# A change to a kernel

A Trainium2 kernel in raw Bass. Each change is traced through the code before it is run; then its result is given, and at the end why.

## The reference

~~~python
import numpy as np
import jax
import jax.numpy as jnp
def _softmax(x, axis=-1):
    return jax.nn.softmax(x, axis=axis)
def _gelu(x):
    return jax.nn.gelu(x, approximate=True)
def _silu(x):
    return jax.nn.silu(x)
def _sigmoid(x):
    return jax.nn.sigmoid(x)
def _layernorm(x, axis=-1, eps=1e-05):
    m = jnp.mean(x, axis=axis, keepdims=True)
    v = jnp.var(x, axis=axis, keepdims=True)
    return (x - m) / jnp.sqrt(v + eps)
def _scatter_add(tgt, idx, src, axis=0):
    return tgt.at[idx].add(src)
def _segment_sum(src, seg, n):
    return jax.ops.segment_sum(src, seg, n)
kernel_name = 'mk_gnn_ffn_d1_gnn_r8_111f4b'
def setup_inputs(seed: int=0):
    np.random.seed(seed)
    _w = jnp.asarray
    def _rec_inputs():
        import jax
        import jax.numpy as jnp
        _gk = jax.random.key(seed)
        x = -8.776e-05 + 1 * jax.random.normal(jax.random.fold_in(_gk, 1), (1250, 512), jnp.float32)
        src = jax.random.randint(jax.random.fold_in(_gk, 2), (20000,), 0, 1250, jnp.int32)
        dst = jnp.minimum((1250 * jax.random.uniform(jax.random.fold_in(_gk, 3), (20000,)) ** 2.0).astype(jnp.int32), 9999)
        _o = jnp.argsort(dst, stable=True)
        src = src[_o]
        dst = dst[_o]
        edge_attr_512 = 2.93046e-05 + 1.00006 * jax.random.normal(jax.random.fold_in(_gk, 11), (20000, 512), jnp.float32)
        return (x, src, dst, edge_attr_512)
    x, src, dst, edge_attr_512 = _rec_inputs()
    def _L0_gnn_setup():
        import jax, jax.numpy as jnp
        import numpy as np
        N, E, D = (1250, 20000, 512)
        BN_EPS = 1e-05
        key = jax.random.key(seed)
        k = jax.random.split(key, 6)
        x = jax.random.normal(k[0], (N, D), dtype=jnp.float32)
        edge_index = jax.random.randint(k[1], (2, E), 0, N, dtype=jnp.int32)
        edge_attr = jax.random.normal(k[2], (E, D), dtype=jnp.float32)
        W1 = jax.random.normal(k[3], (D, D), dtype=jnp.float32) * 0.02
        b1 = jnp.zeros((D,), dtype=jnp.float32)
        W2 = jax.random.normal(k[4], (D, D), dtype=jnp.float32) * 0.02
        b2 = jnp.zeros((D,), dtype=jnp.float32)
        gamma = jnp.ones((D,), dtype=jnp.float32)
        beta = jnp.zeros((D,), dtype=jnp.float32)
        return {'x': x, 'edge_index': edge_index, 'edge_attr': edge_attr, 'W1': W1, 'b1': b1, 'W2': W2, 'b2': b2, 'gamma': gamma, 'beta': beta}
    _L0_gnn_all = _L0_gnn_setup()
    _L0_gnn_in = {k: v for k, v in _L0_gnn_all.items() if k in ('W1', 'b1', 'W2', 'b2', 'gamma', 'beta')}
    del _L0_gnn_all
    def _L0_ffn_setup():
        import jax, jax.numpy as jnp
        import numpy as np
        B, S, D, H, E, K = (2, 256, 512, 1024, 8, 2)
        def _moe(x, router_w, w_gate, w_up, w_down):
            bsz, seq, d = x.shape
            flat = x.reshape(-1, d)
            logits = flat @ router_w.T
            topk_vals, topk_idx = jax.lax.top_k(logits, K)
            topk_w = jax.nn.softmax(topk_vals, axis=-1)
            s = flat.shape[0]
            dense_w = jnp.zeros((s, E), dtype=flat.dtype).at[jnp.arange(s)[:, None], topk_idx].add(topk_w)
            g = jnp.einsum('sd,edh->esh', flat, w_gate)
            u = jnp.einsum('sd,edh->esh', flat, w_up)
            y = jnp.einsum('esh,ehd->esd', jax.nn.silu(g) * u, w_down)
            out = jnp.einsum('esd,se->sd', y, dense_w)
            return out.reshape(bsz, seq, d)
        key = jax.random.key(seed)
        k1, k2, k3, k4, k5 = jax.random.split(key, 5)
        return {'x': jax.random.normal(k1, (B, S, D), dtype=jnp.float32), 'router_w': jax.random.normal(k2, (E, D), dtype=jnp.float32) * D ** (-0.5), 'w_gate': jax.random.normal(k3, (E, D, H), dtype=jnp.float32) * D ** (-0.5), 'w_up': jax.random.normal(k4, (E, D, H), dtype=jnp.float32) * D ** (-0.5), 'w_down': jax.random.normal(k5, (E, H, D), dtype=jnp.float32) * H ** (-0.5)}
    _L0_ffn_all = _L0_ffn_setup()
    _L0_ffn_in = {k: v for k, v in _L0_ffn_all.items() if k in ('router_w', 'w_gate', 'w_up', 'w_down')}
    del _L0_ffn_all
    return {'x': x, 'src': src, 'dst': dst, 'edge_attr_512': edge_attr_512, 'L0_gnn_W1': _L0_gnn_in['W1'], 'L0_gnn_b1': _L0_gnn_in['b1'], 'L0_gnn_W2': _L0_gnn_in['W2'], 'L0_gnn_b2': _L0_gnn_in['b2'], 'L0_gnn_gamma': _L0_gnn_in['gamma'], 'L0_gnn_beta': _L0_gnn_in['beta'], 'L0_ffn_router_w': _L0_ffn_in['router_w'], 'L0_ffn_w_gate': _L0_ffn_in['w_gate'], 'L0_ffn_w_up': _L0_ffn_in['w_up'], 'L0_ffn_w_down': _L0_ffn_in['w_down']}
def reference(x, src, dst, edge_attr_512, L0_gnn_W1, L0_gnn_b1, L0_gnn_W2, L0_gnn_b2, L0_gnn_gamma, L0_gnn_beta, L0_ffn_router_w, L0_ffn_w_gate, L0_ffn_w_up, L0_ffn_w_down):
    import jax
    import jax.numpy as jnp
    def _L0_gnn_ref(x, edge_index, edge_attr, W1, b1, W2, b2, gamma, beta):
        import jax, jax.numpy as jnp
        import numpy as np
        N, E, D = (1250, 20000, 512)
        BN_EPS = 1e-05
        src, dst = (edge_index[0], edge_index[1])
        msg = jax.nn.relu(x[src] + edge_attr)
        agg = jax.ops.segment_sum(msg, dst, num_segments=x.shape[0])
        h = x + agg
        h = jax.nn.relu(h @ W1 + b1) @ W2 + b2
        h = x + h
        mean = h.mean(axis=0)
        var = h.var(axis=0)
        h = (h - mean) * jax.lax.rsqrt(var + BN_EPS) * gamma + beta
        return h
    def _L0_ffn_ref(x, router_w, w_gate, w_up, w_down):
        import jax, jax.numpy as jnp
        import numpy as np
        B, S, D, H, E, K = (2, 256, 512, 1024, 8, 2)
        def _moe(x, router_w, w_gate, w_up, w_down):
            bsz, seq, d = x.shape
            flat = x.reshape(-1, d)
            logits = flat @ router_w.T
            topk_vals, topk_idx = jax.lax.top_k(logits, K)
            topk_w = jax.nn.softmax(topk_vals, axis=-1)
            s = flat.shape[0]
            dense_w = jnp.zeros((s, E), dtype=flat.dtype).at[jnp.arange(s)[:, None], topk_idx].add(topk_w)
            g = jnp.einsum('sd,edh->esh', flat, w_gate)
            u = jnp.einsum('sd,edh->esh', flat, w_up)
            y = jnp.einsum('esh,ehd->esd', jax.nn.silu(g) * u, w_down)
            out = jnp.einsum('esd,se->sd', y, dense_w)
            return out.reshape(bsz, seq, d)
        return _moe(x, router_w, w_gate, w_up, w_down)
    edge_index = jnp.stack([src, dst])
    x = x + _L0_gnn_ref(_layernorm(x, axis=-1), edge_index, edge_attr_512, L0_gnn_W1, L0_gnn_b1, L0_gnn_W2, L0_gnn_b2, L0_gnn_gamma, L0_gnn_beta)
    x = x + _L0_ffn_ref(_layernorm(x, axis=-1)[None], L0_ffn_router_w, L0_ffn_w_gate, L0_ffn_w_up, L0_ffn_w_down)[0]
    return x
_drawn_inputs = setup_inputs
def setup_inputs(seed=0):
    import zlib
    import numpy as np
    out = dict(_drawn_inputs(seed))
    spreads = {'L0_gnn_b1': (0.0, 0.497),
     'L0_gnn_b2': (0.0, 0.8),
     'L0_gnn_gamma': (1.0, 0.2),
     'L0_gnn_beta': (0.0, 0.1)}
    factors = {}
    for name, (base, spread) in spreads.items():
        noise = np.random.default_rng([zlib.crc32(name.encode()), seed]).standard_normal(out[name].shape)
        drawn = base * np.exp(spread * noise) if base else spread * noise
        out[name] = jnp.asarray(drawn.astype(out[name].dtype))
    for name, factor in factors.items():
        out[name] = (out[name] * factor).astype(out[name].dtype)
    return out
~~~

## The kernel

This version passes the check below. Parts that the changes do not touch are left out, as marked.

~~~python
from contextlib import ExitStack
import concourse.bass as bass
from concourse import mybir
F32 = mybir.dt.float32
F32R = mybir.dt.float32r
F16 = mybir.dt.float16
I32 = mybir.dt.int32
ALU = mybir.AluOpType
ACT = mybir.ActivationFunctionType
AX = mybir.AxisListType
P = 128
BANK = 512
EPS = 1e-5
FAR = -3.0e38
def gnn_moe_program(nc, x, src, dst, edge_attr, W1, b1, W2, b2, gamma, beta,
                    router_w, w_gate, w_up, w_down, out):
    N, D = x.shape
    E = src.shape[0]
    NX, _, H = w_gate.shape
    NT = -(-N // P)
    LASTN = N - (NT - 1) * P
    NP = NT * P
    KD, KH = D // P, H // P
    J = 4
# ... lines 25 to 31 left out
    SLOTS = (2 * N + NX * P) // P
    SURE = -(-2 * N // P)
    CHUNKS = [(0, BANK), (BANK, BANK), (2 * BANK, NP - 2 * BANK)]
# ... lines 35 to 45 left out
    X2_DVE = range(HALF, HALF + 3)
    X2T_ACT = (0, 1, 2, 3, 6, 8)
    X2T_DVE = [c for c in range(NT) if c not in X2T_ACT]
    RROWS = 8
# ... lines 50 to 56 stand in the diff
        def sem(name):
            return ctx.enter_context(nc.semaphore(name))
        KB = 1024
        base = -(-nc.sbuf_base // 64) * 64
        O_XN, O_AGG, O_RAW, O_G = 20 * KB, 40 * KB, 60 * KB, 84 * KB
        ctx.enter_context(nc.sbuf_tensor("arena", [P, 188 * KB + 64], mybir.dt.uint8))
        def at(name, offset, shape, dt=F32):
            return nc.alloc_sbuf_tensor_at(name, [P, *shape], dt, offset=base + offset)
        x_sb = at("x_sb", 0, [NT, D])
        xn = at("xn", O_XN, [NT, D])
        rT_h, rT_l = (at(f"rT_{c}", O_XN + i * 2 * KB, [KD, P], F32R) for i, c in enumerate("hl"))
        hid = at("hid", O_XN + 4 * KB, [H])
        hidT_h, hidT_l = (at(f"hidT_{c}", O_XN + (8 + 4 * i) * KB, [KH, P], F32R) for i, c in enumerate("hl"))
        row_cur = at("row_cur", O_XN + 16 * KB, [D])
        xnT = at("xnT", O_XN, [NT, KD, P])
        agg = at("agg", O_AGG, [NT, D])
        oT = at("oT", O_AGG, [KD, NP])
        rows = at("rows", O_AGG, [RROWS, D])
        raw = at("raw", O_RAW, [SRING, PIECE])
        u32 = raw[:, 2, 0:2 * BANK].rearrange("p (r n) -> p r n", r=2)
        ea = at("ea", O_G, [RING, J, D])
        xg = at("xg", O_G + 40 * KB, [RING, J, D])
        hT_h, hT_l = (at(f"hT_{c}", O_G + i * 20 * KB, [KD, NP], F32R) for i, c in enumerate("hl"))
        uT_h, uT_l = (at(f"uT_{c}", O_G + (40 + 16 * i) * KB, [2, KD, BANK], F32R) for i, c in enumerate("hl"))
        ids_i = nc.alloc_sbuf_tensor_at("ids_i", [NSTEP, 2, STEP], I32, offset=base + O_G + 80 * KB)
        ids_f = nc.alloc_sbuf_tensor_at("ids_f", [NSTEP, 2, STEP], F32, offset=base + O_G + 84 * KB)
        node_i = at("node_i", O_G + 88 * KB, [NP], I32)
        W1_h, W2_h, W2_l = (at(n, O_G + (80 + 8 * i) * KB, [KD, D], F32R)
                            for i, n in enumerate(("W1_h", "W2_h", "W2_l")))
# ... lines 86 to 97 stand in the diff
        ones = sb("ones", [P, P], F16)
        node = sb("node", [P, NP], F16)
        onehot = sb("onehot", [P, J, P])
        tok_i = sb("tok_i", [P, NT], I32)
        tok = sb("tok", [P, NT])
        valid = sb("valid", [P, NT])
# ... lines 104 to 108 left out
        srcT = sb("srcT", [P, NSTEP, J], I32)
        idx = sb("idx", [P, RING, J], I32)
        span = sb("span", [NSTEP, 2])
        span_i = sb("span_i", [1, 2, NSTEP], I32)
        span_f = sb("span_f", [1, 2, NSTEP])
        span_v = sb("span_v", [1, 2, NSTEP], I32)
# ... lines 115 to 121 left out
        em8_i = sb("em8_i", [P, NX], I32)
# ... lines 123 to 129 left out
        M = sb("M", [P, NT, NX], F16)
        cnt = sb("cnt", [P, NX])
        v12 = sb("v12", [P, 2, NT])
        i12 = sb("i12", [P, 2, NT])
        w12 = sb("w12", [P, 2, NT])
        wt = sb("wt", [P, 3, NT])
        cnt_i = sb("cnt_i", [P, 2, NX], I32)
# ... lines 137 to 151 stand in the diff
        s_const, s_padx, s_padids, s_zero, s_fill = sems("s_const s_padx s_padids s_zero s_fill")
        s_xin = [sem(f"s_xin{g}") for g in range(len(GROUPS))]
        s_var, s_std, s_shift, s_xna, s_xnv, s_xnd = sems("s_var s_std s_shift s_xna s_xnv s_xnd")
        s_agg0, s_xnt, s_xntc = sems("s_agg0 s_xnt s_xntc")
        s_ids, s_idf, s_span, s_tps, s_idx, s_spanv = sems("s_ids s_idf s_span s_tps s_idx s_spanv")
        s_vec, s_w12, s_w12h, s_w12l, s_dve = sems("s_vec s_w12 s_w12h s_w12l s_dve")
        s_ea = [sem(f"s_ea{r}") for r in range(RING)]
        s_xg = [sem(f"s_xg{r}") for r in range(RING)]
        s_idxc, s_idxr, s_sum, s_msg, s_step = sems("s_idxc s_idxr s_sum s_msg s_step")
        s_hot, s_seg, s_acc, s_agg = sems("s_hot s_seg s_acc s_agg")
        s_tr, s_trh, s_trl = sems("s_tr s_trh s_trl")
        s_l1, s_u, s_uh, s_ul, s_l2, s_l2c = sems("s_l1 s_u s_uh s_ul s_l2 s_l2c")
        s_bvar, s_bstd, s_bsc, s_bna, s_bnd = sems("s_bvar s_bstd s_bsc s_bna s_bnd")
        s_oTt, s_x1, s_var2, s_std2, s_shift2 = sems("s_oTt s_x1 s_var2 s_std2 s_shift2")
        s_x2a, s_x2v, s_x2d = sems("s_x2a s_x2v s_x2d")
        s_x2t, s_x2ca, s_x2cv, s_log = sems("s_x2t s_x2ca s_x2cv s_log")
        s_d, s_ex, s_M, s_rank = sems("s_d s_ex s_M s_rank")
        s_tab, s_hotr, s_slot, s_sloti = sems("s_tab s_hotr s_slot s_sloti")
        s_rows, s_rrdy, s_rcur, s_rt, s_rh, s_rl = sems("s_rows s_rrdy s_rcur s_rt s_rh s_rl")
# ... lines 171 to 179 stand in the diff
        def row_tile(n):
            return nc.s_assert_within(n, 0, SLOTS, skip_runtime_bounds_check_because="at most SLOTS tiles")
        def normed(engine, g, b):
            engine.wait_ge(s_xna, g + 1)
            engine.wait_ge(s_xnv, b - (g + 1))
        @block.sync
        def _(sp):
            for g, (a, b) in enumerate(GROUPS):
                if b < NT:
                    sp.dma_start(x_sb[:, a:b, :], xrows(x, a, b)).then_inc(s_xin[g], 16)
                else:
                    sp.wait_ge(s_padx, 1)
                    sp.dma_start(x_sb[0:LASTN, NT - 1, :], x[(NT - 1) * P:N, :]).then_inc(s_xin[g], 16)
            sp.wait_ge(s_ids, 64)
            def load_edges(g, r):
                sp.dma_start(ea[:, r, :, :],
                             edge_attr[bass.ds(g * STEP, STEP), :].rearrange("(p j) d -> p j d", j=J)
                             ).then_inc(s_ea[r], 16)
            AHEAD = 2
            for r in range(RING):
                if r == AHEAD:
                    sp.wait_ge(s_xnd, 16 * len(GROUPS))
                load_edges(r, r)
            with sp.Fori(1, ROUNDS - 1) as i:
                for r in range(RING):
                    g = i * RING + r
                    sp.wait_ge(s_step, g - RING + 1)
                    load_edges(g, r)
            for r in range(RING):
                g = NSTEP - RING + r
                sp.wait_ge(s_step, g - RING + 1)
                if g < NFULL:
                    load_edges(g, r)
                else:
                    sp.dma_start(ea[0:TAILP, r, 0, :], edge_attr[g * STEP:E, :]).then_inc(s_ea[r], 16)
# ... lines 215 to 226 left out
            sp.wait_ge(s_w12l, 2)
            load_gu(0, 1)
            sp.wait_ge(s_ul, NC * KD)
            load_gu(0, 2)
            sp.wait_ge(s_l1, NC * KD)
            load_gu(0, 0)
            def rest(e):
                sp.wait_ge(s_gul, e * GUC + 1)
                load_gu(e, 3)
                for c in range(DC):
                    sp.wait_ge(s_gul, e * GUC + (c + 2))
                    load_dn(e, c)
            rest(0)
            with sp.Fori(1, NX) as e:
                sp.wait_ge(s_gul, e * GUC)
                load_gu(e, 0)
                for k in (1, 2):
# ... lines 244 to 254 stand in the diff
            pool.memset(before[:, :], 1.0).then_inc(s_zero, 1)
            pool.memset(ones[:, :], 1.0).then_inc(s_zero, 1)
            pool.memset(y_sb[:, :], 0.0).then_inc(s_zero, 1)
            pool.memset(slot_i[:, :], 0).then_inc(s_zero, 1)
            pool.wait_ge(s_zero, 3)
# ... lines 260 to 263 left out
            pool.iota(node_i[:, :], pattern=[[1, NP]], base=0, channel_multiplier=0).then_inc(s_const, 1)
            pool.iota(tok_i[:, :], pattern=[[P, NT]], base=0, channel_multiplier=1).then_inc(s_const, 1)
            pool.iota(em8_i[:, :], pattern=[[1, NX]], base=-NX, channel_multiplier=0).then_inc(s_const, 1)
            def gathers(g, count, r, parts=P, width=J):
                pool.tensor_copy(idx[:, r, :], srcT[:, bass.ds(g, 1), :].rearrange("p a j -> p (a j)")
                                 ).then_inc(s_idxc, 1)
                pool.wait_ge(s_idxc, count)
                pool.sem_inc(s_idxr, 1)
                for j in range(width):
                    pool.indirect_dma_start(xg[0:parts, r, j, :], None, xn_dram[:, :],
                                            bass.IndirectOffsetOnAxis(ap=idx[0:parts, r, j:j + 1], axis=0)
# ... lines 275 to 284 left out
            for r in range(RING):
                g = NSTEP - RING + r
                pool.wait_ge(s_sum, g - RING + 1)
                if g < NFULL:
                    gathers(g, g + 1, r)
                else:
# ... lines 291 to 310 stand in the diff
            for t, v in enumerate((src, dst)):
                act.dma_start(ids_i[0:NFULL, t, :], v[0:NFULL * STEP].rearrange("(g e) -> g e", e=STEP)
                              ).then_inc(s_ids, 16)
                act.dma_start(ids_i[NFULL:NSTEP, t, :].rearrange("g (p j) -> g p j", j=J)[:, 0:TAILP, 0:1],
# ... lines 315 to 320 left out
            for g, (a, b) in enumerate(GROUPS):
# ... lines 322 to 324 left out
                act.activation(xn[:, a, :], x_sb[:, a, :], ACT.Identity, bias=shift[:, a:a + 1],
                               scale=rstd[:, a:a + 1]).then_inc(s_xna, 1)
                normed(act, g, b)
                if b < NT:
                    act.dma_start(xrows(xn_dram, a, b), xn[:, a:b, :]).then_inc(s_xnd, 16)
                else:
                    act.dma_start(xn_dram[(NT - 1) * P:N, :], xn[0:LASTN, NT - 1, :]).then_inc(s_xnd, 16)
# ... lines 332 to 335 left out
            for g, (a, b) in enumerate(GROUPS):
                act.wait_ge(s_agg0, g + 1)
                for c in range(a, b):
                    act.wait_ge(s_xnt, c + 1)
                    act.copy(xnT[:, c, :, :], ps[:, 2 + c % 2, :].rearrange("p (k n) -> p k n", k=KD)
# ... lines 341 to 347 left out
                act.activation(ea[:, r, 0:width, :], ea[:, r, 0:width, :], ACT.Relu).then_inc(s_msg, 1)
            with act.Fori(0, ROUNDS - 1) as i:
                for r in range(RING):
                    relu(r, i * RING + (r + 1))
# ... lines 352 to 360 stand in the diff
                    act.copy(hT_h[:, :, c * P:(c + 1) * P],
                             ps[:, TURNED[c % 4], :].rearrange("p (k n) -> p k n", k=KD)).then_inc(s_trh, 1)
            aggregate_high(0, EARLY)
            for n, (lo, w) in enumerate(CHUNKS):
                for m in range(KD):
# ... lines 366 to 371 left out
                    act.activation(u32[:, i % 2, 0:w], ps[:, 5 + i % 2, 0:w], ACT.Relu,
# ... lines 373 to 389 left out
            def token(c):
                act.wait_ge(s_x2t, c + 1)
                act.copy(x2T[:, c % 4, :, :], ps[:, 3 + c % 4, :].rearrange("p (k n) -> p k n", k=KD)
                         ).then_inc(s_x2ca, 1)
            for half in (0, 1):
# ... lines 395 to 398 left out
                for c in range(a, b):
                    if c not in X2_DVE:
                        act.activation(xn[:, c, :], x_sb[:, c, :], ACT.Identity, bias=shift[:, c:c + 1],
                                       scale=rstd[:, c:c + 1]).then_inc(s_x2a, 1)
                act.wait_ge(s_x2a, b - half * len(X2_DVE))
                if half:
                    act.wait_ge(s_x2v, len(X2_DVE))
                act.dma_start(xrows(x2_dram, a, b), xn[:, a:b, :]).then_inc(s_x2d, 16)
# ... lines 407 to 412 stand in the diff
                r = (GUC + c) % SRING
                act.wait_ge(s_raw[r], 32 * (e * 2 + 2))
                act.copy(dn_h[c][:, :], raw[:, r, :]).then_inc(s_dnh, 1)
            def silu(n):
                act.wait_ge(s_gu, n * GUC + GUC)
                act.activation(hid[:, :], ps[:, 0:2, :].rearrange("p a b -> p (a b)"), ACT.Silu).then_inc(s_sig, 1)
            def rows_high(n):
                act.wait_ge(s_rt, n + 1)
                act.copy(rT_h[:, :, :], ps[:, 7, :].rearrange("p (k n) -> p k n", k=KD)).then_inc(s_rh, 1)
            def hidden_high(n):
                for half in (0, 1):
# ... lines 424 to 432 stand in the diff
            rows_high(0)
            silu(0)
            rows_high(1)
            part_dn(1, 0)
            act.wait_ge(s_tab, 1)
            last = act.value_load(last_i[0:1, 0:1], min_val=SURE - 1, max_val=SLOTS - 1)
            with act.Fori(0, last) as j:
# ... lines 440 to 442 left out
                changes = act.value_load(tile_v[0:1, 1, bass.ds(m, 1)], min_val=0, max_val=1)
                with act.If(changes):
                    e = act.value_load(tile_v[0:1, 0, bass.ds(m, 1)], min_val=0, max_val=NX - 1) + 1
                    for k in range(GUC - 1):
                        act.wait_ge(s_gu, m * GUC + (k + 1))
                        part_gu(k, e)
                silu(m)
                rows_high(n + 2)
# ... lines 451 to 457 stand in the diff
                    for c in range(DC):
# ... lines 459 to 467 stand in the diff
            def fresh(ins):
                chain[0] += 1
                ins.then_inc(s_dve, 1)
            def settled():
                dve.wait_ge(s_dve, chain[0])
            def link(ins):
                fresh(ins)
                settled()
            fresh(dve.memset(warm[:, :], 1.0))
            fresh(dve.memset(ids_i[:, 0, :], 0))
            settled()
            dve.memset(ids_i[:, 1, :], NOWHERE).then_inc(s_padids, 1)
            dve.memset(x_sb[:, NT - 1, :], 0.0).then_inc(s_padx, 1)
            fresh(dve.memset(first[:, :], 0.0))
            fresh(dve.memset(ps[:, 0, :], 0.0))
            settled()
            dve.sem_inc(s_acc, 1)
            dve.sem_inc(s_seg, J)
# ... lines 486 to 497 left out
            for g, (a, b) in enumerate(GROUPS):
# ... lines 499 to 505 left out
                for c in range(a + 1, b):
                    dve.tensor_scalar(xn[:, c, :], x_sb[:, c, :], rstd[:, c:c + 1], shift[:, c:c + 1],
                                      ALU.mult, ALU.add).then_inc(s_xnv, 1)
# ... lines 509 to 511 left out
            dve.tensor_reduce(span[:, 0:1], ids_f[:, 1, :], AX.X, ALU.min).then_inc(s_span, 1)
            dve.tensor_reduce(span[:, 1:2], ids_f[:, 1, :], AX.X, ALU.max).then_inc(s_span, 1)
            dve.wait_ge(s_const, 5)
            fresh(dve.tensor_copy(node[:, :], node_i[:, :]))
            fresh(dve.tensor_copy(tok[:, :], tok_i[:, :]))
            fresh(dve.tensor_copy(em8[:, :], em8_i[:, :]))
            dve.wait_ge(s_tps, 1)
            dve.tensor_copy(srcT[:, :, :], ps[:, 4, 0:J * NSTEP].rearrange("p (j g) -> p g j", j=J)
                            ).then_inc(s_idx, 1)
            fresh(dve.tensor_copy(dstT[:, :, :], ps[:, 5, 0:J * NSTEP].rearrange("p (j g) -> p g j", j=J)))
            dve.wait_ge(s_tps, 2)
            link(dve.tensor_copy(span_i[:, :, :], ps[0:1, 6, 0:2 * NSTEP].rearrange("p (t g) -> p t g", t=2)))
            link(dve.tensor_scalar(span_v[:, :, :], span_i[:, :, :], 7, None, ALU.arith_shift_right))
            link(dve.tensor_copy(span_f[:, :, :], span_v[:, :, :]))
            dve.tensor_scalar(span_v[:, :, :], span_f[:, :, :], float(NT - 1), None, ALU.min).then_inc(s_spanv, 1)
            for g, (a, b) in enumerate(GROUPS):
# ... lines 528 to 534 stand in the diff
            settled()
            def add(r, count, width=J):
                dve.wait_ge(s_ea[r], count * 16)
                dve.wait_ge(s_xg[r], count * 16 * J - 16 * (J - width))
                dve.tensor_tensor(ea[:, r, 0:width, :], ea[:, r, 0:width, :], xg[:, r, 0:width, :], ALU.add
# ... lines 540 to 544 left out
            def accumulate(u):
                k = dve.snap(behind, min_val=0, max_val=NT - 1)
                dve.wait_ge(s_seg, u * J)
                dve.wait_ge(s_acc, u)
                a = agg[:, bass.ds(k, 1), :].rearrange("p a d -> p (a d)")
                b = ps[:, bass.ds((u + 1) % 2, 1), :].rearrange("p a d -> p (a d)")
                dve.tensor_tensor(a, a, b, ALU.add).then_inc(s_acc, 1)
# ... lines 552 to 566 left out
            for i, (w, h) in enumerate(((W1_l, W1_h), (W2_l, W2_h))):
                dve.wait_ge(s_w12h, i + 1)
                dve.tensor_tensor(w[:, :, :], raw[:, i, :].rearrange("p (k d) -> p k d", k=KD),
                                  h[:, :, :].bitcast(F32), ALU.subtract).then_inc(s_w12l, 1)
# ... lines 571 to 583 left out
            dve.sem_inc(s_agg, 1)
            def aggregate_low(a, b):
                for c in range(a, b):
                    dve.wait_ge(s_trh, c + 1)
                    dve.tensor_tensor(hT_l[:, :, c * P:(c + 1) * P],
                                      ps[:, TURNED[c % 4], :].rearrange("p (k n) -> p k n", k=KD),
                                      hT_h[:, :, c * P:(c + 1) * P].bitcast(F32), ALU.subtract).then_inc(s_trl, 1)
            def hidden_low(n):
                lo, w = CHUNKS[n]
                for m in range(KD):
# ... lines 594 to 597 left out
                    dve.tensor_tensor(uT_l[:, n % 2, m, 0:w], u32[:, i % 2, 0:w],
                                      uT_h[:, n % 2, m, 0:w].bitcast(F32), ALU.subtract).then_inc(s_ul, 1)
            def second(n):
                lo, w = CHUNKS[n]
                for m in range(KD):
# ... lines 603 to 606 left out
                    dve.scalar_tensor_tensor(out=tiles_of(oT[:, m, lo:lo + w]), in0=tiles_of(ps[:, i % 2, 0:w]),
                                             scalar=vecT[:, 1, m:m + 1], in1=xnT[:, lo // P:(lo + w) // P, m, :],
                                             op0=ALU.add, op1=ALU.add).then_inc(s_l2c, 1)
# ... lines 610 to 621 left out
            dve.tensor_scalar(bmv[:, :, 1], bmv[:, :, 1], EPS, None, ALU.add).then_inc(s_bvar, 1)
# ... lines 623 to 626 left out
            dve.tensor_tensor(bsc[:, 2, :], vecT[:, 3, :], bsc[:, 0, :], ALU.subtract).then_inc(s_bsc, 1)
            dve.wait_ge(s_bsc, 1)
            for half in (0, 1):
                cols = slice(half * HALF * P, (half + 1) * HALF * P)
                for m in range(KD // 2, KD):
                    dve.tensor_scalar(oT[:, m, cols], oT[:, m, cols], bsc[:, 1, m:m + 1], bsc[:, 2, m:m + 1],
                                      ALU.mult, ALU.add).then_inc(s_bnd, 1)
            for half in (0, 1):
                a, b = half * HALF, (half + 1) * HALF
                for c in range(a, b):
                    dve.wait_ge(s_oTt, c + 1)
                    dve.tensor_tensor(x_sb[:, c, :], x_sb[:, c, :], ps[:, c % 2, :], ALU.add).then_inc(s_x1, 1)
# ... lines 639 to 644 left out
            for c in X2_DVE:
                dve.tensor_scalar(xn[:, c, :], x_sb[:, c, :], rstd[:, c:c + 1], shift[:, c:c + 1],
                                  ALU.mult, ALU.add).then_inc(s_x2v, 1)
# ... lines 648 to 651 left out
            def part_gu(k, e):
                dve.wait_ge(s_guh, e * GUC + (k + 1))
                dve.tensor_tensor(gu_l[k][:, :], raw[:, k % SRING, :], gu_h[k][:, :].bitcast(F32),
                                  ALU.subtract).then_inc(s_gul, 1)
# ... lines 656 to 661 left out
            for k, (logit, mask) in enumerate(((L, M1), (L2, M2))):
                link(dve.tensor_reduce(v12[:, k, :], logit[:, :, :], AX.X, ALU.max))
                link(dve.tensor_tensor(t8[:, :, :], logit[:, :, :], spread(v12[:, k, :]), ALU.is_equal))
                link(dve.tensor_tensor(t8[:, :, :], t8[:, :, :], em8_b, ALU.mult))
                link(dve.tensor_reduce(i12[:, k, :], t8[:, :, :], AX.X, ALU.min))
                link(dve.tensor_tensor(mask[:, :, :], em8_b, spread(i12[:, k, :]), ALU.is_equal))
                if k == 0:
                    link(dve.scalar_tensor_tensor(out=L2[:, :, :], in0=M1[:, :, :], scalar=FAR, in1=L[:, :, :],
                                                  op0=ALU.mult, op1=ALU.add))
            dve.tensor_tensor(wt[:, 0, :], v12[:, 1, :], v12[:, 0, :], ALU.subtract).then_inc(s_d, 1)
            fresh(dve.tensor_tensor(M1[:, :, :], M1[:, :, :], spread(valid[:, :]), ALU.mult))
            fresh(dve.tensor_tensor(M2[:, :, :], M2[:, :, :], spread(valid[:, :]), ALU.mult))
            settled()
            dve.tensor_tensor(M[:, :, :], M1[:, :, :], M2[:, :, :], ALU.add).then_inc(s_M, 1)
            part_gu(1, 0)
            dve.wait_ge(s_ex, 1)
# ... lines 678 to 683 stand in the diff
            link(dve.tensor_scalar(cnt_i[:, 1, :], cnt_i[:, 0, :], 7, None, ALU.arith_shift_right))
            link(dve.tensor_scalar(tiles[:, :], cnt_i[:, 1, :], 1.0, None, ALU.max))
            for e in range(NX):
                link(dve.tensor_tensor(first[:, e + 1:e + 2], first[:, e:e + 1], tiles[:, e:e + 1], ALU.add))
            link(dve.scalar_tensor_tensor(out=t8[:, :, :],
                                          in0=first[:, 0:NX].unsqueeze(1).broadcast_to([P, NT, NX]), scalar=float(P),
                                          in1=ps[:, 0, 0:NT * NX].rearrange("p (c e) -> p c e", e=NX),
                                          op0=ALU.mult, op1=ALU.add))
            fresh(dve.tensor_tensor(t9[:, :, :], t8[:, :, :], M1[:, :, :], ALU.mult))
            fresh(dve.tensor_tensor(L2[:, :, :], t8[:, :, :], M2[:, :, :], ALU.mult))
            settled()
            fresh(dve.tensor_reduce(pos[:, 0, :], t9[:, :, :], AX.X, ALU.add))
            fresh(dve.tensor_reduce(pos[:, 1, :], L2[:, :, :], AX.X, ALU.add))
            settled()
            link(dve.tensor_copy(pos_i[:, :, :], pos[:, :, :]))
            flat = pos_i[:, :, :].rearrange("p k c -> p (k c)")
            fresh(dve.tensor_scalar(ps_i[:, 0, :], flat, P - 1, None, ALU.bitwise_and))
# ... lines 701 to 718 stand in the diff
                                    starts, ALU.is_ge))
            fresh(dve.tensor_tensor(cmp7[:, 1, :, :],
# ... lines 721 to 727 stand in the diff
            dve.sem_inc(s_tab, 1)
            def part_dn(c, e):
                dve.wait_ge(s_dnh, e * DC + (c + 1))
                dve.tensor_tensor(dn_l[c][:, :], raw[:, (GUC + c) % SRING, :], dn_h[c][:, :].bitcast(F32),
                                  ALU.subtract).then_inc(s_dnl, 1)
            def row_copy(n):
# ... lines 734 to 736 left out
                dve.tensor_scalar(row_cur[:, :], rows[:, bass.ds(n % RROWS, 1), :].rearrange("p a d -> p (a d)"),
                                  1.0, None, ALU.mult).then_inc(s_rcur, 1)
            def rows_low(n):
                dve.wait_ge(s_rh, n + 1)
                dve.tensor_tensor(rT_l[:, :, :], ps[:, 7, :].rearrange("p (k n) -> p k n", k=KD),
                                  rT_h[:, :, :].bitcast(F32), ALU.subtract).then_inc(s_rl, 1)
            def multiply(n):
                dve.wait_ge(s_sig, n + 1)
                dve.tensor_tensor(hid[:, :], hid[:, :], ps[:, 2:4, :].rearrange("p a b -> p (a b)"), ALU.mult
                                  ).then_inc(s_hid, 1)
            def hidden_low_part(n):
                for half in (0, 1):
                    dve.wait_ge(s_hh, n * 2 + (half + 1))
                    a = slice(half * 4, half * 4 + 4)
# ... lines 751 to 765 stand in the diff
                part_dn(c, 0)
            last = dve.value_load(last_i[0:1, 0:1], min_val=SURE - 1, max_val=SLOTS - 1)
            with dve.Fori(0, last) as j:
                n = row_tile(j)
# ... lines 770 to 772 left out
                changes = dve.value_load(tile_v[0:1, 1, bass.ds(m, 1)], min_val=0, max_val=1)
                with dve.If(changes):
                    e = dve.value_load(tile_v[0:1, 0, bass.ds(m, 1)], min_val=0, max_val=NX - 1) + 1
# ... lines 776 to 779 left out
                with dve.If(changes):
                    e = dve.value_load(tile_v[0:1, 0, bass.ds(m, 1)], min_val=0, max_val=NX - 1) + 1
                    part_gu(GUC - 1, e)
                result(n)
                changed = dve.value_load(tile_v[0:1, 1, bass.ds(n, 1)], min_val=0, max_val=1)
                with dve.If(changed):
                    e = dve.value_load(tile_v[0:1, 0, bass.ds(n, 1)], min_val=0, max_val=NX - 1) + 1
                    for c in range(DC):
# ... lines 788 to 802 stand in the diff
                cols = source.shape[-1]
                return pe.transpose(ps[0:cols, bank, c0:c0 + parts], source, ident[0:parts, 0:parts])
            def three(outs, left, right, first, last):
                lh, ll = left
                for o, (rh, rl) in zip(outs, right):
                    pe.matmul(o, lh, rh, start=first, stop=False, skip_group_check=True)
                for o, (rh, rl) in zip(outs, right):
                    pe.matmul(o, lh, rl, start=False, stop=False, skip_group_check=True)
                for o, (rh, rl) in zip(outs, right):
                    ins = pe.matmul(o, ll, rh, start=False, stop=last, skip_group_check=True)
                return ins
# ... lines 814 to 839 left out
            def segment(g, r, count, width=J):
# ... lines 841 to 852 left out
                pe.matmul(ps[:, 2, 0:1], ident[:, :], ident[:, 0:1], start=True, stop=True).then_inc(s_step, 1)
# ... lines 854 to 945 left out
            def turn_rows(n):
                pe.wait_ge(s_rcur, n + 1)
# ... lines 948 to 964 left out
            def down(n, e):
                pe.wait_ge(s_ysb, n + 1)
                kk = KH // DC
                for c in range(DC):
                    pe.wait_ge(s_dnl, e * DC + (c + 1))
                    pe.wait_ge(s_hl, n * 2 + (c + 1))
                    for i in range(kk):
                        k = c * kk + i
                        a = slice(i * D, (i + 1) * D)
                        last = three([ps[:, 6, :]], (hidT_h[:, k, :], hidT_l[:, k, :]),
                                     [(dn_h[c][:, a], dn_l[c][:, a])], k == 0, k == KH - 1)
                    last.then_inc(s_y, 1)
            def expert_of(n):
# ... lines 978 to 983 stand in the diff
            with pe.Fori(0, last) as j:
                n = row_tile(j)
                turn_hidden(n)
# ... lines 987 to 993 left out
def kernel(**inputs):
# ... lines 995 to 1004 left out
    out = nc.dram_tensor("out_0_dram", inputs["x"].shape, _mybir.dt.from_np(_np.dtype("float32")),
                         kind="ExternalOutput").ap()
# ... lines 1007 to 1009 left out
~~~

## The check

Each version is built for the chip and then run in the instruction-level simulator with its race detector on. The run must end, and the outputs must be finite and agree with the reference within bounds. A version can fail by a data race, a semaphore race, a deadlock, NaN or inf, wrong values, a read of memory that it has not written, or a refusal by the build. The simulator fills memory that was never written with NaN and refuses most reads of bytes that still belong to an earlier tile. The race detector takes semaphore waits and drains, with what follows from them, as order. Queue order serves between TensorE's matmuls and transposes, except in the row-tile case below; on another engine it does not order a compute instruction's write after an earlier compute instruction's read, whatever the distance. It also counts as data races, when nothing orders them, two engines on one PSUM bank and 32-partition quadrant, reads included; two matmuls from different row tiles of one tiling mode into one bank and quadrant; and two Pool instructions in which different Q7 cores both read or both write the same 16 partitions, the cores being counted from each operand's start partition. A wait on an engine's compute instruction covers its earlier compute instructions. Most reads of SBUF or PSUM bytes last written under another tensor's name are refused, padding included.

## Change 1, to the kernel above

~~~diff
--- before.py
+++ after.py
@@ -50,7 +50,7 @@
     assert (GUC + DC) % SRING == 0 and PIECE == KH // DC * D
     xn_dram = nc.dram_tensor("xn_rows", [N, D], F32, kind="Internal").ap()
     x2_dram = nc.dram_tensor("x2_rows", [NP, D], F32, kind="Internal").ap()
-    y_dram = nc.dram_tensor("y_rows", [SLOTS * P, D], F32, kind="Internal").ap()
+    sum_dram = nc.dram_tensor("sum_rows", [NP + P, D], F32, kind="Internal").ap()
     with ExitStack() as ctx:
         def sb(name, shape, dt=F32):
             return ctx.enter_context(nc.sbuf_tensor(name, shape, dt))
@@ -86,12 +86,13 @@
         W1_l = at("W1_l", O_RAW, [KD, D], F32R)
         x2T = at("x2T", O_AGG, [4, KD, P])
         hot = at("hot", O_G + 72 * KB, [2 * NT, P], F16)
-        slotB = at("slotB", O_G + 77 * KB, [2 * NT, SLOTS], F16)
+        slotE = at("slotE", O_G + 77 * KB, [2 * NT, SLOTS], F16)
+        slotB = at("slotB", O_AGG + 8 * KB, [2 * NT, SLOTS], F16)
+        slotW = at("slotW", O_AGG + 16 * KB, [2 * NT, 3, SLOTS], F16)
         def pieces(name, *places):
             return [at(f"{name}{i}", O_G + k * KB, [PIECE], F32R) for i, k in enumerate(places)]
         gu_h, gu_l = pieces("gu_h", 0, 8, 16, 40), pieces("gu_l", 24, 32, 80, 48)
         dn_h, dn_l = pieces("dn_h", 56, 64), pieces("dn_l", 88, 96)
-        yg = at("yg", O_G, [2, NT, D])
         y_sb = sb("y_sb", [P, D])
         ident = sb("ident", [P, P])
         before = sb("before", [P, P], F16)
@@ -137,15 +138,23 @@
         tiles = sb("tiles", [P, NX])
         first = sb("first", [P, NX + 1])
         last_i = sb("last_i", [1, 1], I32)
-        cmp7 = sb("cmp7", [1, 2, SLOTS, NX - 1])
-        tile_f = sb("tile_f", [1, 2, SLOTS])
-        tile_v = sb("tile_v", [1, 2, SLOTS], I32)
+        cmp7 = sb("cmp7", [1, 2, SLOTS, NX - 1], F16)
+        tile_f = sb("tile_f", [1, 3, SLOTS])
+        tile_v = sb("tile_v", [1, 3, SLOTS], I32)
         pos = sb("pos", [P, 2, NT])
         pos_i = sb("pos_i", [P, 2, NT], I32)
         ps_i = sb("ps_i", [P, 2, 2 * NT], I32)
         ps_f = sb("ps_f", [P, 2, 2 * NT])
         slot_i = sb("slot_i", [P, SLOTS + 1], I32)
         warm = sb("warm", [1, 2])
+        tok1 = sb("tok1", [P, NT])
+        nobody = sb("nobody", [P, 1])
+        unused = sb("unused", [P, SLOTS])
+        target = sb("target", [P, SLOTS], I32)
+        w_rest = sb("w_rest", [P, 2, 2 * NT])
+        w_part = sb("w_part", [P, 3, 2 * NT], F16)
+        w_sum = sb("w_sum", [P, SLOTS])
+        w_slot = sb("w_slot", [P, SLOTS])
         ps = ctx.enter_context(nc.psum_tensor("ps", [P, 8, BANK], F32))
         def sems(names):
             return [sem(n) for n in names.split()]
@@ -171,9 +180,8 @@
         s_raw = [sem(f"s_raw{r}") for r in range(SRING)]
         s_guh, s_gul, s_dnh, s_dnl = sems("s_guh s_gul s_dnh s_dnl")
         s_gu, s_sig, s_hid, s_ht, s_hh, s_hl = sems("s_gu s_sig s_hid s_ht s_hh s_hl")
-        s_y, s_ysb, s_yst, s_yall, s_out, s_outd = sems("s_y s_ysb s_yst s_yall s_out s_outd")
-        s_yg = [sem(f"s_yg{c}") for c in range(NT)]
-        FILLS = 16 * (SLOTS - SURE)
+        s_y, s_ysb, s_sum0, s_added, s_all, s_outd = sems("s_y s_ysb s_sum0 s_added s_all s_outd")
+        s_target, s_wparts, s_wslot = sems("s_target s_wparts s_wslot")
         block = ctx.enter_context(nc.Block())
         def xrows(ap, a, b):
             return ap[a * P:b * P, :].rearrange("(c p) d -> p c d", p=P)
@@ -244,11 +252,12 @@
                     sp.wait_ge(s_dnl, e * DC - DC + k)
                     load_gu(e, k)
                 rest(e)
-            for c in range(NT):
-                sp.wait_ge(s_out, c + 1)
-                m = P if c < NT - 1 else LASTN
-                sp.dma_start(out[c * P:c * P + m, :], x_sb[0:m, c, :]).then_inc(s_outd, 16)
-            sp.wait_ge(s_outd, 16 * NT)
+            sp.wait_ge(s_all, 1)
+            most = N // 16 * 16
+            sp.dma_start(out[0:most, :].rearrange("(a r) d -> a (r d)", a=16),
+                         sum_dram[0:most, :].rearrange("(a r) d -> a (r d)", a=16)).then_inc(s_outd, 16)
+            sp.dma_start(out[most:N, :], sum_dram[most:N, :]).then_inc(s_outd, 16)
+            sp.wait_ge(s_outd, 32)
         @block.gpsimd
         def _(pool):
             pool.memset(ident[:, :], 0.0).then_inc(s_zero, 1)
@@ -291,20 +300,34 @@
                     gathers(g, g + 1, r, TAILP, 1)
             pool.wait_ge(s_sloti, 1)
             pool.wait_ge(s_x2d, 32)
-            for n in range(SLOTS + 1):
-                if n >= RROWS:
-                    pool.wait_ge(s_rcur, n - RROWS + 1)
+            def rows_of(n):
                 pool.indirect_dma_start(rows[:, n % RROWS, :], None, x2_dram[:, :],
                                         bass.IndirectOffsetOnAxis(ap=slot_i[:, n:n + 1], axis=0)
                                         ).then_inc(s_rows, 16)
                 pool.wait_ge(s_rows, 16 * (n + 1))
                 pool.sem_inc(s_rrdy, 1)
-            pool.wait_ge(s_yall, 1)
-            for c in range(NT):
-                for k in (0, 1):
-                    pool.indirect_dma_start(yg[:, k, c, :], None, y_dram[:, :],
-                                            bass.IndirectOffsetOnAxis(ap=pos_i[:, k, c:c + 1], axis=0)
-                                            ).then_inc(s_yg[c], 16)
+            def add_results(n):
+                pool.wait_ge(s_ysb, n + 2)
+                pool.wait_ge(s_added, 16 * (n + 1))
+                pool.indirect_dma_start(sum_dram[:, :], bass.IndirectOffsetOnAxis(ap=target[:, n:n + 1], axis=0),
+                                        y_sb[:, :], None, compute_op=ALU.add).then_inc(s_added, 16)
+            for n in range(RROWS):
+                rows_of(n)
+            pool.dma_start(sum_dram[NP:NP + P, :], y_sb[:, :]).then_inc(s_added, 16)
+            pool.wait_ge(s_sum0, 32)
+            pool.wait_ge(s_target, 1)
+            for n in range(SLOTS):
+                if n < SURE:
+                    add_results(n)
+                else:
+                    with pool.If(pool.value_load(tile_v[0:1, 2, n:n + 1], min_val=0, max_val=1)):
+                        add_results(n)
+                if n + RROWS <= SLOTS:
+                    pool.wait_ge(s_rcur, n + 1)
+                    rows_of(n + RROWS)
+            last = pool.value_load(last_i[0:1, 0:1], min_val=SURE - 1, max_val=SLOTS - 1)
+            pool.wait_ge(s_added, last * 16 + 32)
+            pool.sem_inc(s_all, 1)
         @block.scalar
         def _(act):
             act.wait_ge(s_padids, 1)
@@ -352,9 +375,6 @@
             for r in range(RING):
                 g = NSTEP - RING + r
                 relu(r, g + 1, J if g < NFULL else 1)
-            act.wait_ge(s_zero, 5)
-            for n in range(SURE, SLOTS):
-                act.dma_start(y_dram[n * P:(n + 1) * P, :], y_sb[:, :]).then_inc(s_yst, 16)
             def aggregate_high(a, b):
                 for c in range(a, b):
                     act.wait_ge(s_tr, c + 1)
@@ -407,6 +427,7 @@
                 for c in X2T_ACT:
                     if (c >= HALF) == (half == 1):
                         token(c)
+                act.dma_start(xrows(sum_dram, a, b), x_sb[:, a:b, :]).then_inc(s_sum0, 16)
             act.wait_ge(s_d, 1)
             act.activation(wt[:, 1, :], wt[:, 0, :], ACT.Exp).then_inc(s_ex, 1)
             def part_dn(c, e):
@@ -424,9 +445,6 @@
                     act.wait_ge(s_ht, n * 2 + (half + 1))
                     act.copy(hidT_h[:, half * 4:half * 4 + 4, :],
                              ps[:, 4 + half, :].rearrange("p (k n) -> p k n", k=4)).then_inc(s_hh, 1)
-            def store(n):
-                act.wait_ge(s_ysb, n + 2)
-                act.dma_start(y_dram[bass.ds(n * P, P), :], y_sb[:, :]).then_inc(s_yst, 16)
             act.activation(warm[:, 1:2], warm[:, 0:1], ACT.Silu)
             part_gu(SRING, 0)
             part_dn(0, 0)
@@ -451,7 +469,6 @@
                 with act.If(changes):
                     e = act.value_load(tile_v[0:1, 0, bass.ds(m, 1)], min_val=0, max_val=NX - 1) + 1
                     part_gu(GUC - 1, e)
-                store(n)
                 changed = act.value_load(tile_v[0:1, 1, bass.ds(n, 1)], min_val=0, max_val=1)
                 with act.If(changed):
                     e = act.value_load(tile_v[0:1, 0, bass.ds(n, 1)], min_val=0, max_val=NX - 1) + 1
@@ -459,9 +476,6 @@
                         act.wait_ge(s_y, n * DC + (c + 1))
                         part_dn(c, e)
             hidden_high(last)
-            store(last)
-            act.wait_ge(s_yst, last * 16 + (16 + FILLS))
-            act.sem_inc(s_yall, 1)
         @block.vector
         def _(dve):
             chain = [0]
@@ -528,7 +542,9 @@
                 normed(dve, g, b)
                 dve.tensor_copy(agg[:, a:b, :], xn[:, a:b, :]).then_inc(s_agg0, 1)
             link(dve.tensor_scalar(valid[:, :], tok[:, :], float(N), None, ALU.is_lt))
-            link(dve.tensor_tensor(tok[:, :], tok[:, :], valid[:, :], ALU.mult))
+            fresh(dve.tensor_scalar(nobody[:, :], tok[:, 0:1], float(NP + 1), None, ALU.add))
+            fresh(dve.scalar_tensor_tensor(out=tok1[:, :], in0=tok[:, :], scalar=1.0, in1=valid[:, :],
+                                           op0=ALU.add, op1=ALU.mult))
             dve.wait_ge(s_tps, 3)
             fresh(dve.tensor_copy(vecT[:, :, :], ps[:, 7, 0:4 * KD].rearrange("p (t k) -> p t k", t=4)))
             fresh(dve.tensor_copy(rwT[:, :, :], ps[:, 7, 4 * KD:4 * KD + KD * NX].rearrange("p (k e) -> p k e", k=KD)))
@@ -678,6 +694,13 @@
             link(dve.tensor_scalar(wt[:, 2, :], wt[:, 1, :], 1.0, None, ALU.add))
             link(dve.reciprocal(w12[:, 0, :], wt[:, 2, :]))
             link(dve.tensor_tensor(w12[:, 1, :], wt[:, 1, :], w12[:, 0, :], ALU.mult))
+            w_all = w12[:, :, :].rearrange("p k c -> p (k c)")
+            link(dve.tensor_copy(w_part[:, 0, :], w_all))
+            link(dve.tensor_tensor(w_rest[:, 0, :], w_all, w_part[:, 0, :], ALU.subtract))
+            link(dve.tensor_scalar(w_part[:, 1, :], w_rest[:, 0, :], 2048.0, None, ALU.mult))
+            link(dve.scalar_tensor_tensor(out=w_rest[:, 1, :], in0=w_rest[:, 0, :], scalar=2048.0,
+                                          in1=w_part[:, 1, :], op0=ALU.mult, op1=ALU.subtract))
+            fresh(dve.tensor_scalar(w_part[:, 2, :], w_rest[:, 1, :], 2048.0, None, ALU.mult))
             dve.wait_ge(s_rank, 1)
             link(dve.tensor_reduce(cnt[:, :], ps[:, 1, 0:NT * NX].rearrange("p (c e) -> p e c", e=NX), AX.X, ALU.add))
             link(dve.tensor_scalar(cnt_i[:, 0, :], cnt[:, :], float(P - 1), None, ALU.add))
@@ -701,18 +724,25 @@
             fresh(dve.tensor_scalar(ps_i[:, 1, :], flat, 7, None, ALU.arith_shift_right))
             settled()
             link(dve.tensor_copy(ps_f[:, :, :], ps_i[:, :, :]))
-            link(dve.tensor_tensor(slotB[:, :, :], node[:, 0:SLOTS].unsqueeze(1).broadcast_to([P, 2 * NT, SLOTS]),
+            link(dve.tensor_tensor(slotE[:, :, :], node[:, 0:SLOTS].unsqueeze(1).broadcast_to([P, 2 * NT, SLOTS]),
                                    ps_f[:, 1, :].unsqueeze(2).broadcast_to([P, 2 * NT, SLOTS]), ALU.is_equal))
             for k in (0, 1):
                 part = slice(k * NT, (k + 1) * NT)
-                fresh(dve.tensor_tensor(slotB[:, part, :], slotB[:, part, :],
-                                        tok[:, :].unsqueeze(2).broadcast_to([P, NT, SLOTS]), ALU.mult))
+                fresh(dve.tensor_tensor(slotB[:, part, :], slotE[:, part, :],
+                                        tok1[:, :].unsqueeze(2).broadcast_to([P, NT, SLOTS]), ALU.mult))
                 settled()
                 dve.tensor_tensor(hot[:, part, :], node[:, 0:P].unsqueeze(1).broadcast_to([P, NT, P]),
                                   ps_f[:, 0, part].unsqueeze(2).broadcast_to([P, NT, P]), ALU.is_equal
                                   ).then_inc(s_hotr, 1)
             dve.wait_ge(s_slot, 1)
-            dve.tensor_copy(slot_i[:, 0:SLOTS], ps[:, 2, 0:SLOTS]).then_inc(s_sloti, 1)
+            dve.tensor_scalar(slot_i[:, 0:SLOTS], ps[:, 2, 0:SLOTS], -1.0, 0.0, ALU.add, ALU.max).then_inc(s_sloti, 1)
+            for i in range(3):
+                dve.tensor_tensor(slotW[:, :, i, :], slotE[:, :, :],
+                                  w_part[:, i, :].unsqueeze(2).broadcast_to([P, 2 * NT, SLOTS]), ALU.mult
+                                  ).then_inc(s_wparts, 1)
+            link(dve.tensor_scalar(unused[:, :], ps[:, 2, 0:SLOTS], 0.0, nobody[:, :], ALU.is_equal, ALU.mult))
+            dve.scalar_tensor_tensor(out=target[:, :], in0=ps[:, 2, 0:SLOTS], scalar=-1.0, in1=unused[:, :],
+                                     op0=ALU.add, op1=ALU.add).then_inc(s_target, 1)
             part_gu(2, 0)
             starts = first[0:1, 1:NX].unsqueeze(1).broadcast_to([1, SLOTS, NX - 1])
             fresh(dve.tensor_tensor(cmp7[:, 0, :, :], node[0:1, 0:SLOTS].unsqueeze(2).broadcast_to([1, SLOTS, NX - 1]),
@@ -721,7 +751,9 @@
                                     node[0:1, 1:SLOTS + 1].unsqueeze(2).broadcast_to([1, SLOTS, NX - 1]),
                                     starts, ALU.is_equal))
             settled()
-            link(dve.tensor_reduce(tile_f[:, :, :], cmp7[:, :, :, :], AX.X, ALU.add))
+            fresh(dve.tensor_reduce(tile_f[:, 0:2, :], cmp7[:, :, :, :], AX.X, ALU.add))
+            fresh(dve.tensor_scalar(tile_f[:, 2, :], node[0:1, 0:SLOTS], first[0:1, NX:NX + 1], None, ALU.is_lt))
+            settled()
             fresh(dve.tensor_copy(tile_v[:, :, :], tile_f[:, :, :]))
             fresh(dve.tensor_scalar(last_i[:, :], first[0:1, NX:NX + 1], -1.0, None, ALU.add))
             settled()
@@ -751,15 +783,21 @@
                     dve.tensor_tensor(hidT_l[:, a, :], ps[:, 4 + half, :].rearrange("p (k n) -> p k n", k=4),
                                       hidT_h[:, a, :].bitcast(F32), ALU.subtract).then_inc(s_hl, 1)
             def result(n):
-                dve.wait_ge(s_yst, n * 16 + FILLS)
+                dve.wait_ge(s_added, n * 16 + 16)
                 dve.wait_ge(s_y, n * DC + DC)
-                dve.tensor_copy(y_sb[:, :], ps[:, 6, :]).then_inc(s_ysb, 1)
-            dve.wait_ge(s_yst, FILLS)
-            dve.sem_inc(s_ysb, 1)
+                dve.tensor_scalar(y_sb[:, :], ps[:, 6, :], w_slot[:, bass.ds(n, 1)], None, ALU.mult
+                                  ).then_inc(s_ysb, 1)
             row_copy(0)
             rows_low(0)
             part_gu(3, 0)
             row_copy(1)
+            dve.wait_ge(s_wslot, 1)
+            link(dve.tensor_copy(w_slot[:, :], ps[:, 6, 2 * SLOTS:3 * SLOTS]))
+            for i in (1, 0):
+                link(dve.scalar_tensor_tensor(out=w_sum[:, :] if i else w_slot[:, :],
+                                              in0=w_slot[:, :] if i else w_sum[:, :], scalar=1.0 / 2048,
+                                              in1=ps[:, 6, i * SLOTS:(i + 1) * SLOTS], op0=ALU.mult, op1=ALU.add))
+            dve.sem_inc(s_ysb, 1)
             multiply(0)
             rows_low(1)
             for c in range(DC):
@@ -788,15 +826,6 @@
                         part_dn(c, e)
             hidden_low_part(last)
             result(last)
-            for c in range(NT):
-                dve.wait_ge(s_yg[c], 32)
-                for k in (0, 1):
-                    ins = dve.scalar_tensor_tensor(out=x_sb[:, c, :], in0=yg[:, k, c, :], scalar=w12[:, k, c:c + 1],
-                                                   in1=x_sb[:, c, :], op0=ALU.mult, op1=ALU.add)
-                    if k == 0:
-                        link(ins)
-                    else:
-                        ins.then_inc(s_out, 1)
         @block.tensor
         def _(pe):
             def turn(bank, c0, source, parts=P):
@@ -978,6 +1007,11 @@
                 return pe.value_load(tile_v[0:1, 0, bass.ds(n, 1)], min_val=0, max_val=NX - 1)
             turn_rows(0)
             gate_up(0, 0)
+            pe.wait_ge(s_wparts, 3)
+            for t in range(2 * NT):
+                last = pe.matmul(ps[:, 6, 0:3 * SLOTS], hot[:, t, :],
+                                 slotW[:, t, :, :].rearrange("p i n -> p (i n)"), start=(t == 0), stop=(t == 2 * NT - 1))
+            last.then_inc(s_wslot, 1)
             turn_rows(1)
             pe.wait_ge(s_tab, 1)
             last = pe.value_load(last_i[0:1, 0:1], min_val=SURE - 1, max_val=SLOTS - 1)
~~~

### Trace

1. The diff, in order.
   - `y_dram` becomes `sum_dram`, [NP + P, D].
   - `slotE` takes the old `slotB` place. `slotB` moves to O_AGG+8 KiB, `slotW` is new at O_AGG+16 KiB, and `yg` goes.
   - `cmp7` becomes F16, `tile_f` and `tile_v` gain a third row, and small SBUF tensors are added.
   - Semaphores `s_yst`, `s_yall`, `s_out`, `s_yg` go; `s_sum0`, `s_added`, `s_all`, `s_target`, `s_wparts`, `s_wslot` come.
   - SP now copies `sum_dram` to `out`.
   - Pool interleaves row gathers with accumulating scatters.
   - ACT loses its y stores and gains a store of `x_sb` into `sum_dram`.
   - DVE builds `tok1`, `nobody`, `w_part`, `slotW`, `target`, `w_slot`; `result` scales by `w_slot`.
   - PE gains 20 matmuls into bank 6.

2. Constants: N=1250, NT=10, LASTN=98, NP=1280, SLOTS=(2500+1024)//128=27, SURE=20, KD=4, KH=8. Does the new layout collide? `hot` is 20·128·2=5120 B, ending at O_G+77 KiB. `slotE` is 20·27·2=1080 B there, ending below the `gu_l` piece at 80. `dn_h` ends at 72. `slotW` is 3240 B at O_AGG+16 KiB, past `rows` (16 KiB) and within 20 KiB. `slotB` overlays `rows[4]`. Row gathers wait `s_sloti`, which follows `s_slot`, set after the slot matmuls have read `slotB`. Both overlay `oT`, whose readers finished at `s_oTt`, waited on by DVE earlier. No collision.

3. `s_added` by hand. The pad-row store of `y_sb` gives 16. `add_results(0)` waits 16 and raises it to 32; `add_results(n)` waits 16(n+1). Each wait takes the full count with one DMA in flight, so no partial increments mix. `result(n)` waits `n * 16 + 16`: for n=0 the zero store has read `y_sb`; for n=1, 32, scatter 0 is done. The end wait `last * 16 + 32` equals 16+16(last+1). The Trainium skill's DMA page warns that accumulates into the same bytes lose additions unless the earlier semaphore is awaited; each scatter does await it, and `s_sum0` at 32 covers both x_sb stores.

4. `s_ysb`: DVE's `sem_inc` makes 1, `result(n)` makes n+2, and Pool waits n+2. PE's `down(n)` waits n+1, so it cannot write bank 6 before the `w_slot` reads are settled. In the other direction, the 20 matmuls complete before `s_wslot`, which DVE awaits.

5. Could Pool block? Rows 0..7 are gathered first. After tile n, `s_rcur >= n + 1` then `rows_of(n + 8)`, until n=19 fetches row 27. DVE needs only about two rows ahead, and `last >= 19` guarantees `s_rcur` 20. `tile_v` row 2 is first read by Pool at n=20, after `s_ysb >= 21`; `result(19)` follows the settled `tile_v` and `last_i` writes in DVE's program, and a wait on that compute instruction covers DVE's earlier compute instructions. PE waits `s_wparts` 3 after `gate_up(0, 0)`; DVE issued `slotW` well before `row_copy(0)` and waits `s_wslot` only after `part_gu(3, 0)`. No cycle in the printed lines.

6. Does `gate_up(0, 0)` overwrite bank 2 while DVE builds `target` from it? `turn_rows(0)` waits `s_rcur` 1, from `row_copy(0)`, later on DVE than the `target` instruction. Ordered.

7. Are scatter indices unique? A used slot gives token+1−1. An empty one gives 0−1+(p+NP+1)=1280+p, below NP+P=1408. A tile belongs to one expert and a token chooses an expert once, so no index repeats. `slot_i` clamps −1 to 0, in range.

8. Operand legality. `w_slot` uses one PSUM input and one SBUF input. `target` likewise. fp16 pieces with the 2048 scaling reassemble as p0+(p1+p2/2048)/2048, matching the loop over `(1, 0)`. The matmul output is 81 columns in one bank. No objection.

9. Now the meaning of `w_slot`. The matmul forms, for position m and tile n, the sum over partitions p and t of `hot[p,t,m] * slotE[p,t,n] * w_part`. Which (p,t) match slot (0,0)? `M1` and `M2` are multiplied by `valid`, so for padded tokens (tile 9, partitions 98..127) `t9` and `L2` are all zero, and both `tensor_reduce` sums give `pos` = 0. Then `ps_f` is 0 and 0: `slotE[p,9,0]=slotE[p,19,0]=1` and `hot[p,9,0]=hot[p,19,0]=1` for 30 partitions. They all land on slot (0,0).

10. Is that neutralised? For `slotB` yes: `tok1 = (tok+1)*valid` is 0 there. For `slotW` the factor is `w_part`, taken from `w12`. The printed chain is `wt[:,0]=v12[1]-v12[0]`, Exp, +1, `reciprocal`, product; `valid` appears nowhere, and `w_all` is a plain view of `w12`. `v12` is reduced from `L` and `L2`, before the masks are applied. Earlier code used `w12` per token, where padded rows were never stored, so it needed no mask; the new sum over tokens does.

11. Numbers: for each padded token w1=1/(1+e^d) and w2=e^d·w1, so w1+w2=1. Thirty of them add 30 at `w_slot[0, 0]`. Is (0,0) a real slot? `first[:,0]` is memset to 0 and rank counts earlier tokens, so the first valid token routed to expert 0 has position 0, and its weight becomes w+30. Padded rows of `x_sb` were zeroed by `memset` and pass through finite arithmetic, so nothing suggests NaN.

12. Effect: one output row of 512 elements receives about 30 extra copies of expert 0's output, itself a sizable fraction of 1 per element. That row is off by several units, against outputs of order 1 to 2. A bound on elements or on the overall norm would notice it.

13. Weighing: orderings for `s_added`, `s_ysb`, bank 6 and the overlays close. The unmasked padded weights are certain on every schedule and finite. The forecast is wrong values, in the row of the first token routed to expert 0.

Verdict before the run: it gives wrong values (chance of passing: 5 in 100).

### Result

The version gave wrong values.

~~~text
output 0 (1250, 512): relative error 2.787e-01 (under 2e-2 is asked for); farthest at (0, 421): -48.40263748168945 for 6.297332763671875
~~~

## Trying a fix

Steps 9 to 12 found it: weights of the 30 padded tokens collect at `w_slot[0, 0]`. The farthest element, (0, 421), reads -48.40 for 6.297, an error in row 0 of about 30 times 1.8, and relative error 2.787e-01 fits one such row. `w12` needs `valid`.

~~~diff
--- before.py
+++ after.py
@@ -694,4 +694,5 @@
             link(dve.tensor_scalar(wt[:, 2, :], wt[:, 1, :], 1.0, None, ALU.add))
             link(dve.reciprocal(w12[:, 0, :], wt[:, 2, :]))
+            link(dve.tensor_tensor(w12[:, 0, :], w12[:, 0, :], valid[:, :], ALU.mult))
             link(dve.tensor_tensor(w12[:, 1, :], wt[:, 1, :], w12[:, 0, :], ALU.mult))
             w_all = w12[:, :, :].rearrange("p k c -> p (k c)")
~~~

The mask zeroes `w12[:, 0, :]` for padded tokens, and the next product carries that zero into `w12[:, 1, :]`; `w_part`, `slotW` and the bank 6 sum then give slot (0, 0) only its own weight. Valid tokens are multiplied by 1. `link` orders the added instruction, no tile is added, and no printed wait counts `s_dve` by a fixed number. A second, smaller value error hidden under the first remains possible but unlikely. Chance of passing: 95 in 100.

The patched version passed the check.

The run confirms that masking `w12` removes the wrong values within the check's bounds; the patched version was not run on a chip. The patch cures the fault at its source, since both choices of a padded token now weigh zero. It adds one linked DVE instruction and keeps the whole change. `slotB` needs no such mend, because `tok1` already carries `valid`.

## Why change 1 failed

The deciding rule comes from the code: in a sum over all tokens, a padded token must add nothing to an entry that is used, and an index masked to 0 still names a real slot. In the kernel before the change, the padded tokens' unmasked `w12` scaled only `yg` rows added to `x_sb` rows that the store to `out[c * P:c * P + m, :]` left out. The fault is ordinary arithmetic, so a chip would compute the same wrong row.

The trace in hindsight. The forecast was right, by the real cause: steps 9 to 11 found it.

Step 12 is false in "off by several units": the farthest element is off by about 54.7.

Step 2 (`s_oTt`, `s_slot`) and step 11 ("rank counts earlier tokens") rested partly on left-out lines. The error at row 0 fits the latter. The failing run ended with finite values and no race reported, and the patched version passed with the same semaphores and overlays, which settles the order and layout doubts of steps 2 to 6 for the simulator only.

To carry over. When a change replaces a per-token use of a value by a sum over all tokens, check that padded tokens add nothing to any entry that is used. Masking their index to 0 is not enough where 0 names a real slot.
